# A change to a kernel

A Trainium2 kernel in Tile for eight cores. Each change is traced through the code before it is run; then its result is given, and at the end why.

## The inputs

From the reference program:

~~~python
kernel_name = 'mk_xattn_ffn_d1_seqx_r2_d8ec2c'
~~~

The reference program's inputs, by name, type and shape, before any split over the cores:

~~~text
x: bfloat16 [8, 100, 512]
ctx_1024: bfloat16 [8, 722, 512]
L0_xattn_in_proj_w: bfloat16 [1536, 512]
L0_xattn_in_proj_b: bfloat16 [1536]
L0_xattn_out_proj_w: bfloat16 [512, 512]
L0_xattn_out_proj_b: bfloat16 [512]
L0_xattn_wq: bfloat16 [512, 512]
L0_xattn_bq: bfloat16 [512]
L0_xattn_wk: bfloat16 [512, 512]
L0_xattn_bk: bfloat16 [512]
L0_xattn_wv: bfloat16 [512, 512]
L0_xattn_bv: bfloat16 [512]
L0_xattn_w1: bfloat16 [2048, 512]
L0_xattn_b1: bfloat16 [2048]
L0_xattn_w2: bfloat16 [512, 2048]
L0_xattn_b2: bfloat16 [512]
L0_xattn_g1: bfloat16 [512]
L0_xattn_be1: bfloat16 [512]
L0_xattn_g2: bfloat16 [512]
L0_xattn_be2: bfloat16 [512]
L0_xattn_g3: bfloat16 [512]
L0_xattn_be3: bfloat16 [512]
L0_ffn_Wg: bfloat16 [512, 8]
L0_ffn_w1: bfloat16 [512, 2048]
L0_ffn_w2: bfloat16 [2048, 512]
~~~

## The kernel

This version passes the check below.

~~~python
from concourse import mybir
import concourse.bass as bass
BF = mybir.dt.bfloat16
F32 = mybir.dt.float32
ACT = mybir.ActivationFunctionType
ALU = mybir.AluOpType
AX = mybir.AxisListType
T = 100
M = 722
D = 512
KD = 4
EPS = 1e-05
SCALE = 1.0 / (512.0 ** 0.5)
ALL = ("core_a", "core_b", "hbm")
GROUPS = [list(range(8))]
MB = [(b * 128, 128 if b < 5 else 82) for b in range(6)]
ROWS = [
    ("a", "in_proj_b", 12),
    ("g", "g1", 4),
    ("g", "out_proj_b", 4),
    ("b", "bv", 4),
    ("b", "be1", 4),
    ("b", "g2", 4),
    ("b", "be2", 4),
    ("c", "b1", 2),
    ("c", "b2", 4),
    ("c", "be2c", 4),
    ("c", "g3", 4),
    ("c", "be3", 4),
]
def input_shard_spec():
    return {
        "x": (ALL, None, None),
        "ctx_1024": (ALL, None, None),
        "L0_xattn_out_proj_w": (("core_a", "core_b"), None),
        "L0_xattn_wq": (None, ("core_a", "core_b")),
        "L0_xattn_wk": (None, "hbm"),
        "L0_xattn_wv": (ALL, None),
        "L0_xattn_w1": (ALL, None),
        "L0_xattn_b1": (ALL,),
        "L0_xattn_w2": (None, ALL),
    }
def kernel(tc, ins, outs):
    E = mybir.EngineType
    with (
        tc.sbuf_pool(name="sb", bufs=1) as sb,
        tc.psum_pool(name="ps", bufs=1) as ps,
        tc.manual_schedule(engines={E.PE, E.Pool, E.DVE, E.Activation, E.SP}),
    ):
        body(tc, ins, outs[0], sb, ps)
def body(tc, ins, out, sb, ps):
    nc = tc.nc
    V, S, G, PE, SP = nc.vector, nc.scalar, nc.gpsimd, nc.tensor, nc.sync
    def tile(shape, dt, name):
        return sb.tile(shape, dt, name=name)
    def acc(name):
        return (
            ps.tile([128, 512], F32, name=name + "A", tag="accA", bufs=1)[:, 0:256],
            ps.tile([128, 512], F32, name=name + "B", tag="accB", bufs=1)[:, 0:256],
        )
    def mm(name, dt=F32):
        return ps.tile([128, 512 if dt == F32 else 1024], dt, name=name, tag="mm", bufs=3)
    def pre(name, dt=F32):
        return ps.tile([128, 512 if dt == F32 else 1024], dt, name=name, tag="pre", bufs=2)
    def pair(p):
        return p[:, 0 : 2 * T].rearrange("p (a b) -> p a b", a=2)
    def W(nm):
        return ins["L0_xattn_" + nm]
    def after(dma, ins_):
        tc.add_manual_dep(dma.ins, ins_.ins.name, mybir.DependencyInfo(mybir.DependencyClass.Sync, mybir.DependencyReason.DATA), reason="dma order")
    ident = tile([128, 128], BF, "ident")
    G.memset(ident[:], 0.0)
    G.affine_select(out=ident[:], in_=ident[:], compare_op=ALU.not_equal, fill=1.0, base=0,
                    pattern=[[-1, 128]], channel_multiplier=1)
    warm = tile([128, 128], BF, "warm")
    V.memset(warm[:], 0.0)
    mhalf = tile([128, 1], F32, "mhalf")
    V.memset(mhalf[:], -0.5)
    ones1 = tile([1, T], BF, "ones1")
    V.memset(ones1[:], 1.0)
    x_sb = tile([T, D], BF, "x_sb")
    SP.dma_start(out=x_sb[:], in_=ins["x"].rearrange("b t d -> (b t) d"))
    inw = W("in_proj_w").rearrange("(m k p) d -> m p k d", m=3, p=128)
    wq_s = tile([128, KD, D], BF, "wq_s")
    for h in range(2):
        SP.dma_start(out=wq_s[:, 2 * h : 2 * h + 2, :], in_=inw[0][:, 2 * h : 2 * h + 2, :])
    vecs, row, nrow = {}, {}, {}
    bq_x = tile([128, KD], BF, "bq_x")
    def load_vecs(grp, names, eng):
        if grp not in vecs:
            n = sum(c for g, _, c in ROWS if g == grp)
            vecs[grp], nrow[grp] = tile([128, 128], BF, "vecs" + grp), n
            G.memset(vecs[grp][:], 0.0)
            r = 0
            for g, nm, c in ROWS:
                if g == grp:
                    row[nm] = (grp, r, c)
                    r += c
        for nm in names:
            _, r, c = row[nm]
            d = eng.dma_start(out=vecs[grp][r : r + c, :], in_=W(nm.removesuffix("c")).rearrange("(r c) -> r c", c=128))
        return d
    wo_sh = tile([128, D], BF, "wo_sh")
    SP.dma_start(out=wo_sh[:], in_=W("out_proj_w")[:, :])
    wk_s = tile([128, KD, D], BF, "wk_s")
    tab = tile([1, 1], F32, "tab")
    tab_done = S.copy(tab[:], mhalf[0:1, :])
    after(load_vecs("a", ["in_proj_b"], S), tab_done)
    S.dma_start(out=wk_s[:, :, 0:256], in_=inw[1][:, :, 0:256])
    half = nc.sync.partition_id() % 2
    wv_s = tile([128, KD, 256], BF, "wv_s")
    SP.dma_start(out=wv_s[:], in_=inw[2][:, :, bass.ds(half * 256, 256)])
    SP.dma_start(out=wk_s[:, :, 256:512], in_=inw[1][:, :, 256:512])
    load_vecs("g", ["g1", "out_proj_b"], SP)
    wk_sh = tile([128, KD, 256], BF, "wk_sh")
    SP.dma_start(out=wk_sh[:], in_=W("wk").rearrange("(p k) d -> p k d", p=128))
    wq_c = tile([128, KD, 128], BF, "wq_c")
    SP.dma_start(out=wq_c[:], in_=W("wq").rearrange("(p k) d -> p k d", p=128))
    wv_sh = tile([64, D], BF, "wv_sh")
    SP.dma_start(out=wv_sh[:], in_=W("wv")[:, :])
    w1_sh = tile([128, 2, D], BF, "w1_sh")
    mem = tile([128, 6, D], BF, "mem")
    ctx = ins["ctx_1024"].rearrange("b m d -> (b m) d")
    wg = tile([128, KD, 8], BF, "wg")
    def spare(nm):
        return ps.tile([128, 512], F32, name=nm, tag="dum", bufs=1)
    dum = {"t": spare("dum0")}
    def keep(n, w=512):
        for _ in range(n):
            PE.matmul(dum["t"][:, 0:w], warm[:], warm[:, 0:1].to_broadcast([128, w]), start=True, stop=True)
    keep(6)
    mc = tile([1, 128], BF, "mc")
    ec = tile([1, 8, 128], BF, "ec")
    m1 = [tile([128, 128], BF, "m1%d" % h) for h in range(2)]
    e1 = [tile([128, 8, 128], BF, "e1%d" % h) for h in range(2)]
    m2a = tile([128, 258], BF, "m2a")
    e2a = tile([128, 8, 258], BF, "e2a")
    m2b = tile([128, 256], BF, "m2b")
    e2b = tile([128, 8, 256], BF, "e2b")
    m3 = tile([128, KD * 256], BF, "m3")
    e3 = tile([128, 8, KD * 256], BF, "e3")
    m5 = tile([128, 2], BF, "m5")
    e5 = tile([128, 8, 2], BF, "e5")
    m4 = [tile([128, D], BF, "m4%d" % h) for h in range(2)]
    e4 = [tile([128, 8, D], BF, "e4%d" % h) for h in range(2)]
    PIECES = [(0, 128), (128, 128), (256, 160), (416, 96)]
    fin = [tile([T, w], BF, "fin%d" % i) for i, (_, w) in enumerate(PIECES)]
    eo = [tile([T, 8, 256], BF, "eo%d" % i) for i in range(2)]
    pairs = {"c": (ec, mc), "1a": (e1[0], m1[0]), "1b": (e1[1], m1[1]), "2a": (e2a, m2a), "2b": (e2b, m2b), "3": (e3, m3),
             "5": (e5, m5), "4a": (e4[0], m4[0]), "4b": (e4[1], m4[1]), **{"o%d" % i: (eo[o // 256][:, :, o % 256 : o % 256 + w], fin[i]) for i, (o, w) in enumerate(PIECES)}}
    order = list(pairs)
    with tc.collective(replica_groups=GROUPS, shared_outs=[e[:] for e, _ in pairs.values()], sems=len(pairs)) as cc:
        def bcast(nm):
            dst, src = pairs[nm]
            i = order.index(nm)
            inc = cc.remote_dma_broadcast_einops(dst[:], src[:], remote_sem=cc.sems[i], repeat="R p f -> S p R f")
            cc.wait_inc(cc.sems[i], inc, acquire=[dst[:]])
        vT_f, vT_b = {}, {}
        def load_cols(grp, f32=True):
            n = nrow[grp]
            p = mm("vps" + grp, BF)
            PE.transpose(p[:, 0:n], vecs[grp][0:n, :], ident[0:n, 0:n])
            if f32:
                vT_f[grp] = tile([128, n], F32, "vTf" + grp)
                V.tensor_copy(vT_f[grp][:], p[:, 0:n])
            vT_b[grp] = tile([128, n], BF, "vTb" + grp)
            (S.copy if f32 else V.tensor_copy)(vT_b[grp][:], p[:, 0:n])
        def vT(nm, k):
            g, r, _ = row[nm]
            return vT_f[g][:, r + k : r + k + 1]
        def vB(nm, k):
            g, r, _ = row[nm]
            return vT_b[g][:, r + k : r + k + 1]
        def rows(p, nm, start, stop=False):
            g, r, _ = row[nm]
            for k in range(KD):
                PE.matmul(p(k), ident[:, r + k : r + k + 1].to_broadcast([128, T]), vecs[g][:, :],
                          start=start(k), stop=stop and k == KD - 1)
        def stat_tiles(nm, n=2):
            st = tile([T, n + 1, 6], F32, "st" + nm)
            G.memset(st[:, n, :], 0.0)
            G.memset(st[:, n, 2:3], D * EPS)
            return st, tile([T, 2], F32, "mv" + nm), tile([T, 1], F32, "rs" + nm)
        def scale_eps(t, l):
            V.tensor_scalar(out=t[0][:, 2, 2:3], in0=l, scalar1=D * EPS, scalar2=l, op0=ALU.mult, op1=ALU.mult)
        def stats_second(st, mv, rs, src, i=1):
            V.bn_stats(st[:, i, :], src)
            V.bn_aggr(mv[:], st[:].rearrange("p a b -> p (a b)"))
            G.tensor_tensor(out=rs[:], in0=mv[:, 1:2], in1=mhalf[0:T, :], op=ALU.pow)
        def stats(srcs, t):
            st, mv, rs = t
            V.bn_stats(st[:, 0, :], srcs[0])
            stats_second(st, mv, rs, srcs[1])
            return mv, rs
        def center(srcs, mv, gain, nm):
            n = tile([T, D], BF, "n" + nm)
            for h in range(2):
                c = slice(h * 256, (h + 1) * 256)
                V.scalar_tensor_tensor(out=n[:, c], in0=srcs[h], scalar=mv[:, 0:1], in1=gain[:, c], op0=ALU.subtract, op1=ALU.mult)
            return n
        def diag(rs, nm):
            dr = tile([T, T], BF, "dr" + nm)
            S.activation(out=dr[:], in_=ident[0:T, 0:T], func=ACT.Copy, scale=rs[:])
            return dr
        def scale_T(n, dr, nm, pT=None, then=None):
            dst = tile([128, KD, T], BF, "T" + nm)
            pT = pT or [mm("pT%s%d" % (nm, h)) for h in range(2)]
            for k in range(KD):
                PE.matmul(pT[k // 2][:, (k % 2) * T : (k % 2 + 1) * T], n[:, k * 128 : (k + 1) * 128], dr[:], start=True, stop=True)
            if then:
                then()
            copy2(dst, pT[0], pT[1])
            return dst
        def gain_rows(nm, dt=BF):
            p = pre("p" + nm)
            rows(lambda k: p[0:T, k * 128 : (k + 1) * 128], nm, lambda k: k == 0, True)
            t = tile([T, D], dt, "rows_" + nm)
            S.copy(t[:], p[0:T, :])
            return t
        def copy2(dst, p0, p1):
            V.tensor_copy(dst[:, 0:2, :], pair(p0))
            S.copy(dst[:, 2:4, :], pair(p1))
        def proj_T(lhs, rhs, nm, scale, bias=None):
            dst = tile([128, KD, T], BF, nm)
            for h in range(2):
                p = mm("p%s%d" % (nm, h))
                for j in range(2):
                    o = 2 * h + j
                    for k in range(KD):
                        PE.matmul(p[:, j * T : (j + 1) * T], lhs(k, o), rhs[:, k, :], start=(k == 0), stop=(k == KD - 1))
                if bias is not None:
                    V.scalar_tensor_tensor(out=dst[:, 2 * h : 2 * h + 2, :], in0=pair(p), scalar=scale,
                                           in1=bias[:, 2 * h : 2 * h + 2].unsqueeze(2).to_broadcast([128, 2, T]),
                                           op0=ALU.mult, op1=ALU.add)
                elif h == 0:
                    V.tensor_scalar(out=dst[:, 0:2, :], in0=pair(p), scalar1=scale, scalar2=None, op0=ALU.mult)
                else:
                    S.mul(dst[:, 2:4, :], pair(p), scale)
            return dst
        mv0, rs0 = stats([x_sb[:, 0:256], x_sb[:, 256:512]], stat_tiles("0"))
        G.dma_start(out=bq_x[:], in_=W("bq").rearrange("(p k) -> p k", k=KD))
        load_vecs("b", ["bv", "be1"], G)
        G.dma_start(out=w1_sh[:], in_=W("w1").rearrange("(k p) d -> p k d", p=128))
        load_vecs("b", ["g2", "be2"], G)
        wqT = tile([128, KD, D], BF, "wqT")
        def wq_T(h, i, p):
            for j in range(2):
                for kk in range(2):
                    b = 2 * i + j
                    PE.transpose(p[:, j * 256 + kk * 128 : j * 256 + kk * 128 + 128], wq_s[:, 2 * h + kk, b * 128 : (b + 1) * 128], ident[:])
            (V.tensor_copy if h == 1 else S.copy)(wqT[:, 2 * i : 2 * i + 2, h * 256 : (h + 1) * 256],
                                                  p[:, 0:512].rearrange("p (a b) -> p a b", a=2))
        t_n = tile([T, D], BF, "t_n")
        V.tensor_scalar(out=t_n[:], in0=x_sb[:], scalar1=mv0[:, 0:1], scalar2=rs0[:], op0=ALU.subtract, op1=ALU.mult)
        wq_T(0, 0, mm("pwq00", BF))
        wq_T(0, 1, mm("pwq01", BF))
        wq_T(1, 0, mm("pwq10", BF))
        tT = tile([128, KD, T], BF, "tT")
        pt = [ps.tile([128, 1024], BF, name="ptT%d" % h, tag="acc" + "AB"[h], bufs=1) for h in range(2)]
        for k in range(KD):
            PE.transpose(pt[k // 2][:, (k % 2) * T : (k % 2 + 1) * T], t_n[:, k * 128 : (k + 1) * 128], ident[0:T, 0:T])
        copy2(tT, pt[0], pt[1])
        wq_T(1, 1, pre("pwq11", BF))
        pwo = pre("pwo", BF)
        for k in range(KD):
            PE.transpose(pwo[:, k * 128 : (k + 1) * 128], wo_sh[:, k * 128 : (k + 1) * 128], ident[:])
        woT = tile([128, KD, 128], BF, "woT")
        S.copy(woT[:], pwo[:, 0:512].rearrange("p (k f) -> p k f", k=KD))
        load_cols("a")
        qT = proj_T(lambda k, o: wqT[:, k, o * 128 : (o + 1) * 128], tT, "qT", 1.0, vT_f["a"][:, 0:KD])
        pb = pre("pb")
        def b_part(b):
            for k in range(KD):
                PE.matmul(pb[:, b * 128 : (b + 1) * 128], wv_s[:, k, b * 128 : (b + 1) * 128], woT[:, k, :],
                          start=(k == 0), stop=(k == KD - 1))
        b_part(0)
        b_part(1)
        V.tensor_copy(m1[0][:], pb[:, 0:128])
        bcast("1a")
        S.copy(m1[1][:], pb[:, 128:256])
        bcast("1b")
        gT = proj_T(lambda k, o: wk_s[:, k, o * 128 : (o + 1) * 128], qT, "gT", SCALE)
        pcr = pre("pcr")
        for k in range(KD):
            PE.matmul(pcr[0:1, 0:128], vB("in_proj_b", 8 + k), woT[:, k, :], start=(k == 0), stop=(k == KD - 1))
        mc_done = S.copy(mc[:], pcr[0:1, 0:128])
        bcast("c")
        st1, st2, st3, st4 = [stat_tiles(nm, 3 if nm == "3" else 2) for nm in "1234"]
        d = SP.dma_start(out=mem[:, 0:3, :], in_=ctx[0:384, :].rearrange("(k p) d -> p k d", p=128))
        after(d, mc_done)
        load_cols("g")
        g1c = tile([128, KD], F32, "g1c")
        V.tensor_copy(g1c[:, 0:2], vT_f["g"][:, 0:2])
        V.tensor_scalar(out=g1c[:, 2:4], in0=vT_f["g"][:, 2:4], scalar1=-1.0, scalar2=None, op0=ALU.mult)
        psc = mm("psc")
        for k in range(KD):
            PE.matmul(psc[0:T, 0:T], gT[:, k, :], tT[:, k, :], start=(k == 0), stop=(k == KD - 1))
        pa = pre("pa")
        for k in range(KD):
            PE.matmul(pa[:, 0:256], wq_c[:, k, :], wk_sh[:, k, :], start=(k == 0), stop=(k == KD - 1))
        for j in range(2):
            for k in range(KD):
                PE.matmul(pa[:, 256 + j : 257 + j], wk_sh[:, k, j * 128 : (j + 1) * 128], bq_x[:, k : k + 1],
                          start=(k == 0), stop=(k == KD - 1))
        nmx = tile([T, 1], F32, "nmx")
        V.tensor_reduce(out=nmx[:], in_=psc[0:T, 0:T], axis=AX.X, op=ALU.max, negate=True)
        p_sb = tile([T, T], BF, "p_sb")
        rsum = tile([T, 1], F32, "rsum")
        S.activation(out=p_sb[:], in_=psc[0:T, 0:T], func=ACT.Exp, bias=nmx[:], accum_out=rsum[:])
        m2_done = S.copy(m2a[:], pa[:, 0:258])
        bcast("2a")
        d = SP.dma_start(out=mem[:, 3:5, :], in_=ctx[384:640, :].rearrange("(k p) d -> p k d", p=128))
        after(d, m2_done)
        SP.dma_start(out=mem[0:82, 5, :], in_=ctx[640:722, :])
        w2_sh = tile([128, KD, 256], BF, "w2_sh")
        SP.dma_start(out=w2_sh[:], in_=W("w2").rearrange("(k p) d -> p k d", p=128))
        SP.dma_start(out=wg[:], in_=ins["L0_ffn_Wg"].rearrange("(k p) d -> p k d", p=128))
        f1 = tile([128, KD, 2048], BF, "f1")
        f1_src = ins["L0_ffn_w1"].rearrange("(k p) f -> p k f", p=128)
        SP.dma_start(out=f1[:, 0:2, 0:256], in_=f1_src[:, 0:2, 0:256])
        load_vecs("c", ["b1", "b2", "be2c", "g3", "be3"], G)
        ptn = pre("ptn")
        PE.matmul(ptn[0:T, :], ident[0:T, 0:T], t_n[:], start=True, stop=False)
        ppt = mm("ppt", BF)
        PE.transpose(ppt[0:T, 0:T], p_sb[:], ident[0:T, 0:T])
        rows(lambda k: ptn[0:T, k * 128 : (k + 1) * 128], "out_proj_b", lambda k: False)
        pT = tile([T, T], BF, "pT")
        V.tensor_copy(pT[:], ppt[0:T, 0:T])
        dl = tile([T, T], BF, "dl")
        V.tensor_scalar(out=dl[:], in0=ident[0:T, 0:T], scalar1=rsum[:], scalar2=None, op0=ALU.mult)
        sT = tile([128, KD, T], BF, "sT")
        pst = [mm("psT%d" % h) for h in range(2)]
        for k in range(KD):
            PE.matmul(pst[k // 2][:, (k % 2) * T : (k % 2 + 1) * T], t_n[:, k * 128 : (k + 1) * 128], pT[:], start=True, stop=True)
        PE.matmul(ptn[0:T, :], ones1[:], ec[:, 0::2, :], start=False, stop=True)
        copy2(sT, pst[0], pst[1])
        tnb = tile([T, D], BF, "tnb")
        S.copy(tnb[:], ptn[0:T, :])
        scale_eps(st1, rsum[:])
        a_sa = acc("a_sa")
        def sa_part(h, ks):
            for k in ks:
                PE.matmul(a_sa[h][0:T, :], sT[:, k, :], e1[k % 2][:, 4 * h + k // 2 : 4 * h + 4 : 2, :],
                          start=(k == 0), stop=False)
        for h in range(2):
            sa_part(h, (0, 2))
        for h in range(2):
            sa_part(h, (1, 3))
            PE.matmul(a_sa[h][0:T, :], dl[:], tnb[:, h * 256 : (h + 1) * 256], start=False, stop=True)
        memT = tile([128, KD, M], BF, "memT")
        def mem_T(part, h):
            p = pre("pmT%d%d" % (part, h), BF)
            o0 = 384 * part
            w = (384, 338)[part]
            for j in range(2):
                for b in range(3):
                    o, n = MB[3 * part + b]
                    c = j * w + b * 128
                    PE.transpose(p[:, c : c + n], mem[0:n, 3 * part + b, (2 * h + j) * 128 : (2 * h + j + 1) * 128], ident[0:n, 0:n])
            return memT[:, 2 * h : 2 * h + 2, o0 : o0 + w], p[:, 0 : 2 * w].rearrange("p (a b) -> p a b", a=2)
        sa = [a_sa[h][0:T, :] for h in range(2)]
        mv1, rs1 = stats(sa, st1)
        pwv = mm("pwv", BF)
        for k in range(KD):
            PE.transpose(pwv[:, k * 64 : (k + 1) * 64], wv_sh[:, k * 128 : (k + 1) * 128], ident[0:64, 0:64])
        S.copy(m2b[:], pwv[:, 0:256])
        bcast("2b")
        mT00, mT01 = mem_T(0, 0), mem_T(0, 1)
        n1 = tile([T, D], BF, "n1")
        V.tensor_scalar(out=n1[:, 0:256], in0=sa[0], scalar1=mv1[:, 0:1], scalar2=None, op0=ALU.subtract)
        S.activation(out=n1[:, 256:512], in_=sa[1], func=ACT.Identity, scale=-1.0, bias=mv1[:, 0:1])
        S.copy(*mT00)
        load_cols("b", False)
        pw1 = mm("pw1", BF)
        for k in range(KD):
            for j in range(2):
                PE.transpose(pw1[:, k * 256 + j * 128 : k * 256 + j * 128 + 128], w1_sh[:, j, k * 128 : (k + 1) * 128], ident[:])
        dr1 = tile([T, T], BF, "dr1")
        V.tensor_scalar(out=dr1[:], in0=ident[0:T, 0:T], scalar1=rs1[:], scalar2=None, op0=ALU.mult)
        bqs = tile([128, KD], F32, "bqs")
        V.tensor_scalar(out=bqs[:].rearrange("p (a b) -> p a b", a=2), in0=e2a[:, 0:2, 256:258], scalar1=SCALE, scalar2=None, op0=ALU.mult)
        x1T = tile([128, KD, T], BF, "T1")
        pT1 = [ps.tile([128, 512], F32, name="pT1%d" % h, tag="acc" + "AB"[h], bufs=1) for h in range(2)]
        for k in range(KD):
            PE.matmul(pT1[k // 3][:, (k % 3) * T : (k % 3 + 1) * T], n1[:, k * 128 : (k + 1) * 128], dr1[:], start=True, stop=True)
        V.tensor_tensor(out=x1T[:, 0:3, :], in0=pT1[0][:, 0 : 3 * T].rearrange("p (a b) -> p a b", a=3),
                        in1=g1c[:, 0:3].unsqueeze(2).to_broadcast([128, 3, T]), op=ALU.mult)
        S.activation(out=x1T[:, 3, :], in_=pT1[1][:, 0:T], func=ACT.Copy, scale=g1c[:, 3:4])
        prc = spare("prc")
        for o in range(KD):
            for k in range(KD):
                PE.matmul(prc[:, o : o + 1], e2a[:, 2 * k + o // 2, (o % 2) * 128 : (o % 2) * 128 + 128], vB("be1", k),
                          start=(k == 0), stop=(k == KD - 1))
        mT10 = mem_T(1, 0)
        rcs = tile([128, KD], F32, "rcs")
        V.scalar_tensor_tensor(out=rcs[:], in0=prc[:, 0:KD], scalar=SCALE, in1=bqs[:], op0=ALU.mult, op1=ALU.add)
        V.tensor_copy(*mT01)
        S.copy(m3[:], pw1[:])
        bcast("3")
        pr = spare("pr")
        cT = proj_T(lambda k, o: e2a[:, 2 * k + o // 2, (o % 2) * 128 : (o % 2) * 128 + 128], x1T, "cT", SCALE, rcs)
        mT11 = mem_T(1, 1)
        V.tensor_copy(*mT10)
        S.copy(*mT11)
        CH = [(0, 384), (384, 338)]
        mx = tile([T, 2], F32, "mx")
        nmx = tile([T, 2], F32, "nmx_c")
        pe = tile([T, M], BF, "pe")
        sm = tile([T, 2], F32, "sm")
        pcs = [mm("pcs%d" % c) for c in range(2)]
        def scores(c):
            o, n = CH[c]
            for k in range(KD):
                PE.matmul(pcs[c][0:T, 0:n], cT[:, k, :], memT[:, k, o : o + n], start=(k == 0), stop=(k == KD - 1))
        scores(0)
        scores(1)
        def w2_T(hh, p):
            for j in range(2):
                for kk in range(2):
                    k = 2 * hh + kk
                    c = j * 256 + kk * 128
                    PE.transpose(p[:, c : c + 128], w2_sh[:, k, j * 128 : (j + 1) * 128], ident[:])
            return p
        pw20 = w2_T(0, ps.tile([128, 1024], BF, name="pw20", tag="accA", bufs=1))
        pb1 = pre("pb1")
        for j in range(2):
            for k in range(KD):
                PE.matmul(pb1[:, j : j + 1], m3[:, k * 256 + j * 128 : k * 256 + j * 128 + 128], vB("be2", k),
                          start=(k == 0), stop=False)
            r = row["b1"][1]
            PE.matmul(pb1[:, j : j + 1], vecs["c"][:, :], ident[:, r + j : r + j + 1], start=False, stop=True)
        rows(lambda k: pr[0:T, k * 128 : (k + 1) * 128], "bv", lambda k: k == 0)
        rows(lambda k: pr[0:T, k * 128 : (k + 1) * 128], "be1", lambda k: False)
        for k in range(KD):
            PE.matmul(pr[0:T, k * 128 : (k + 1) * 128], x1T[:, k, :], ident[:, :], start=False, stop=(k == KD - 1))
        V.tensor_reduce(out=nmx[:, 0:1], in_=pcs[0][0:T, 0:384], axis=AX.X, op=ALU.max, negate=True)
        S.activation(out=pe[:, 0:384], in_=pcs[0][0:T, 0:384], func=ACT.Exp, bias=nmx[:, 0:1], accum_out=sm[:, 0:1])
        V.tensor_reduce(out=mx[:, 0:1], in_=pcs[1][0:T, 0:338], axis=AX.X, op=ALU.max, negate=True)
        V.tensor_tensor(out=nmx[:, 1:2], in0=nmx[:, 0:1], in1=mx[:, 0:1], op=ALU.min)
        V.tensor_copy(m5[:], pb1[:, 0:2])
        bcast("5")
        a0 = tile([T, 1], F32, "a0")
        S.activation(out=a0[:], in_=nmx[:, 0:1], func=ACT.Exp, bias=nmx[:, 1:2], scale=-1.0)
        S.activation(out=pe[:, 384:722], in_=pcs[1][0:T, 0:338], func=ACT.Exp, bias=nmx[:, 1:2], accum_out=sm[:, 1:2])
        da = tile([T, T], BF, "da")
        V.tensor_scalar(out=da[:], in0=ident[0:T, 0:T], scalar1=a0[:], scalar2=None, op0=ALU.mult)
        g2r = tile([T, D], BF, "rows_g2")
        pg2 = pre("pg2")
        rows(lambda k: pg2[0:T, k * 128 : (k + 1) * 128], "g2", lambda k: k == 0, True)
        peT = tile([128, 6, T], BF, "peT")
        ppe = [mm("ppe0"), mm("ppe1", BF), pre("ppe2")]
        V.tensor_copy(m4[0][:], pw20[:, 0:512])
        bcast("4a")
        for b in range(6):
            o, n = MB[b]
            i, j = (0, b) if b < 2 else (2, 0) if b == 2 else (1, b - 3)
            if b < 3:
                PE.matmul(ppe[i][:, j * T : (j + 1) * T], pe[:, o : o + n], da[:], start=True, stop=True)
            else:
                PE.transpose(ppe[i][0:n, j * T : (j + 1) * T], pe[:, o : o + n], ident[0:T, 0:T])
        V.tensor_copy(peT[:, 0:2, :], pair(ppe[0]))
        S.copy(peT[:, 2, :], ppe[2][:, 0:T])
        V.tensor_copy(peT[:, 3:5, :], pair(ppe[1]))
        V.tensor_copy(peT[0:82, 5, :], ppe[1][0:82, 2 * T : 3 * T])
        S.copy(g2r[:], pg2[0:T, :])
        rb = tile([T, D], BF, "rb")
        S.copy(rb[:], pr[0:T, :])
        dum["t"] = spare("dum1")
        f2 = tile([128, 16, D], BF, "f2")
        f2_src = ins["L0_ffn_w2"].rearrange("(k p) f -> p k f", p=128)
        a_ca = acc("a_ca")
        uT = tile([128, KD, T], BF, "uT")
        put = [mm("puT%d" % h) for h in range(2)]
        def u_part(h, bs):
            for j in range(2):
                d = 2 * h + j
                for b in bs:
                    o, n = MB[b]
                    PE.matmul(put[h][:, j * T : (j + 1) * T], mem[0:n, b, d * 128 : (d + 1) * 128], peT[0:n, b, :],
                              start=(j == 0 and b == 0), stop=(j == 1 and b == 5))
        u_part(0, (0, 1, 2))
        u_part(0, (3, 4, 5))
        u_part(1, (0, 1, 2))
        u_part(1, (3, 4, 5))
        copy2(uT, put[0], put[1])
        l2 = tile([T, 1], F32, "l2")
        V.scalar_tensor_tensor(out=l2[:], in0=sm[:, 0:1], scalar=a0[:], in1=sm[:, 1:2], op0=ALU.mult, op1=ALU.add)
        dl2 = tile([T, T], BF, "dl2")
        V.tensor_scalar(out=dl2[:], in0=ident[0:T, 0:T], scalar1=l2[:], scalar2=None, op0=ALU.mult)
        scale_eps(st2, l2[:])
        def ca_part(h, ks):
            for k in ks:
                PE.matmul(a_ca[h][0:T, :], uT[:, k, :], e2b[:, 4 * h : 4 * h + 4, k * 64 : (k + 1) * 64], start=(k == 0),
                          stop=False)
        for h in range(2):
            ca_part(h, (0, 1))
        for h in range(2):
            ca_part(h, (2, 3))
            PE.matmul(a_ca[h][0:T, :], dl2[:], rb[:, h * 256 : (h + 1) * 256], start=False, stop=True)
        ca = [a_ca[h][0:T, :] for h in range(2)]
        mv2, rs2 = stats(ca, st2)
        n2 = center(ca, mv2, g2r, "2")
        b1c = tile([128, 16], F32, "b1c")
        pw21 = w2_T(1, mm("pw21", BF))
        S.copy(m4[1][:], pw21[:, 0:512])
        bcast("4b")
        gb3 = tile([T, D], F32, "rows_g3")
        pg3 = pre("pg3")
        rows(lambda k: pg3[0:T, k * 128 : (k + 1) * 128], "g3", lambda k: k == 0, True)
        sg3 = tile([T, 1], F32, "sg3")
        S.activation(out=gb3[:], in_=pg3[0:T, :], func=ACT.Identity, accum_out=sg3[:])
        xb = tile([T, D], F32, "xb")
        xb16 = tile([T, D], BF, "xb16")
        px = pre("pxb")
        rows(lambda k: px[0:T, k * 128 : (k + 1) * 128], "be3", lambda k: k == 0)
        PE.matmul(px[0:T, :], ident[0:T, 0:T], x_sb[:], start=False, stop=True)
        sel = tile([128, KD], BF, "sel")
        r2, r3 = row["b2"][1], row["be2c"][1]
        G.tensor_tensor(out=sel[:], in0=ident[:, r2 : r2 + KD], in1=ident[:, r3 : r3 + KD], op=ALU.add)
        a_ff = acc("a_ff")
        a_fc = pre("a_fc")
        def ff_dst(d):
            return a_ff[0][0:T, d * 128 : (d + 1) * 128] if d < 2 else (a_ff[1] if d == 2 else a_fc)[0:T, 0:128]
        keep(3)
        dr2 = diag(rs2, "2")
        def add_x2():
            PE.matmul(a_ff[0][0:T, 0:256], dr2[:], n2[:, 0:256], start=True, stop=False)
            for k in (2, 3):
                PE.matmul(ff_dst(k), dr2[:], n2[:, k * 128 : (k + 1) * 128], start=True, stop=False)
            for k in range(KD):
                PE.matmul(ff_dst(k), sel[:, k : k + 1].to_broadcast([128, T]), vecs["c"][:, :], start=False, stop=False)
        x2T = scale_T(n2, dr2, "2", None, add_x2)
        b1_done = V.tensor_copy(b1c[:].rearrange("p (a b) -> p a b", a=8), e5[:, :, :])
        for ks, fs in ((slice(2, 4), slice(0, 256)), (slice(0, 4), slice(256, 1024)), (slice(0, 4), slice(1024, 2048))):
            d = SP.dma_start(out=f1[:, ks, fs], in_=f1_src[:, ks, fs])
            after(d, b1_done)
        for h in range(2):
            for a, b in ((0, 8), (8, 16)) if h == 0 else ((0, 8), (8, 12), (12, 16)):
                SP.dma_start(out=f2[:, a:b, h * 256 : (h + 1) * 256], in_=f2_src[:, a:b, h * 256 : (h + 1) * 256])
        sxb = tile([T, 1], F32, "sxb")
        S.activation(out=xb[:], in_=px[0:T, :], func=ACT.Identity, accum_out=sxb[:])
        nxm = tile([T, 1], F32, "nxm")
        G.tensor_scalar(out=nxm[:], in0=sxb[:], scalar1=-1.0 / D, scalar2=0.0, op0=ALU.mult, op1=ALU.add)
        G.tensor_scalar(out=xb16[:], in0=xb[:], scalar1=nxm[:], scalar2=1.0, op0=ALU.add, op1=ALU.mult)
        gm3 = tile([T, 1], F32, "gm3")
        G.tensor_scalar(out=gm3[:], in0=sg3[:], scalar1=1.0 / D, scalar2=0.0, op0=ALU.mult, op1=ALU.add)
        gc3 = tile([T, D], BF, "gc3")
        G.tensor_scalar(out=gc3[:], in0=gb3[:], scalar1=gm3[:], scalar2=-1.0, op0=ALU.subtract, op1=ALU.mult)
        def ffn_up(lhs, rhs, nm, bias, hooks={}):
            h = tile([128, 16, T], BF, "h" + nm)
            for q in range(8):
                p = mm("ph%s%d" % (nm, q))
                for j in range(2):
                    f = 2 * q + j
                    for k in range(KD):
                        PE.matmul(p[:, j * T : (j + 1) * T], lhs(k, f), rhs[:, k, :], start=(k == 0), stop=(k == KD - 1))
                if bias is None:
                    S.activation(out=h[:, 2 * q : 2 * q + 2, :], in_=pair(p), func=ACT.Relu)
                else:
                    for j in range(2):
                        f = 2 * q + j
                        src = p[:, j * T : (j + 1) * T]
                        if q % 2 == 0:
                            V.tensor_scalar(out=h[:, f, :], in0=src, scalar1=bias[:, f : f + 1], scalar2=0.0, op0=ALU.add, op1=ALU.max)
                        else:
                            S.activation(out=h[:, f, :], in_=src, func=ACT.Relu, bias=bias[:, f : f + 1])
                if q in hooks:
                    hooks[q]()
            return h
        def ffn_down(h, w, nm, dst, hooks={}):
            yT = tile([128, 3, T], BF, "yT" + nm)
            def back(d):
                PE.matmul(dst(d), yT[:, d, :], ident[:, :], start=False, stop=(d > 0))
                if d in hooks:
                    hooks[d]()
            for d in range(3):
                p = mm("pd%s%d" % (nm, d))
                for f in range(16):
                    PE.matmul(p[:, 0:T], w(f, d), h[:, f, :], start=(f == 0), stop=(f == 15))
                    if d > 0 and f == 10:
                        back(d - 1)
                S.copy(yT[:, d, :], p[:, 0:T])
            for f in range(16):
                PE.matmul(dst(3), h[:, f, :], w(f, 3), start=False, stop=(f == 15))
                if f == 8:
                    back(2)
            if 3 in hooks:
                hooks[3]()
        h1 = ffn_up(lambda k, f: e3[:, f // 2, k * 256 + (f % 2) * 128 : k * 256 + (f % 2) * 128 + 128], x2T, "1", b1c)
        st, mv3, rs3 = st3
        z16 = tile([T, D], BF, "z16")
        sz = tile([T, 3], F32, "sz")
        sz2 = tile([T, 1], F32, "sz2")
        def z_part(i, o, w, src):
            V.scalar_tensor_tensor(out=z16[:, o : o + w], in0=src, scalar=1.0, in1=gb3[:, o : o + w], op0=ALU.mult, op1=ALU.mult,
                                   accum_out=sz[:, i : i + 1])
        def part_a():
            V.bn_stats(st[:, 0, :], a_ff[0][0:T, :])
            z_part(0, 0, 256, a_ff[0][0:T, :])
        def part_b():
            V.bn_stats(st[:, 1, :], ff_dst(2))
            z_part(1, 256, 128, ff_dst(2))
            G.tensor_tensor(out=sz2[:], in0=sz[:, 0:1], in1=sz[:, 1:2], op=ALU.add)
        ffn_down(h1, lambda f, d: e4[d // 2][:, f // 2, (f % 2) * 256 + (d % 2) * 128 : (f % 2) * 256 + (d % 2) * 128 + 128], "1",
                 ff_dst, {1: part_a, 2: part_b})
        pn = [mm("pn%d" % h) for h in range(2)]
        for k in range(KD):
            PE.matmul(pn[k // 2][:, (k % 2) * T : (k % 2 + 1) * T], xb16[:, k * 128 : (k + 1) * 128], ident[0:T, 0:T],
                      start=(k % 2 == 0), stop=False)
        keep(5)
        keep(1, 192)
        V.bn_stats(st[:, 2, :], ff_dst(3))
        z_part(2, 384, 128, ff_dst(3))
        V.bn_aggr(mv3[:], st[:].rearrange("p a b -> p (a b)"))
        G.tensor_tensor(out=rs3[:], in0=mv3[:, 1:2], in1=mhalf[0:T, :], op=ALU.pow)
        nzm = tile([T, 1], F32, "nzm")
        V.tensor_scalar(out=nzm[:], in0=sz[:, 2:3], scalar1=sz2[:], scalar2=-1.0 / D, op0=ALU.add, op1=ALU.mult)
        zc16 = tile([T, D], BF, "zc16")
        zn = tile([T, D], F32, "zn")
        def z_neg(c):
            V.scalar_tensor_tensor(out=zn[:, c], in0=gb3[:, c], scalar=mv3[:, 0:1], in1=z16[:, c], op0=ALU.mult, op1=ALU.subtract)
        V.tensor_scalar(out=zc16[:, 0:256], in0=gc3[:, 0:256], scalar1=mv3[:, 0:1], scalar2=nzm[:], op0=ALU.mult, op1=ALU.add)
        S.activation(out=zc16[:, 256:512], in_=gc3[:, 256:512], func=ACT.Identity, scale=mv3[:, 0:1], bias=nzm[:])
        dr3 = tile([T, T], BF, "dr3")
        V.tensor_scalar(out=dr3[:], in0=ident[0:T, 0:T], scalar1=rs3[:], scalar2=None, op0=ALU.mult)
        z_neg(slice(0, 256))
        n4T = tile([128, KD, T], BF, "n4T")
        for h in range(2):
            for src in (z16, zc16):
                for k in (2 * h, 2 * h + 1):
                    PE.matmul(pn[h][:, (k % 2) * T : (k % 2 + 1) * T], src[:, k * 128 : (k + 1) * 128], dr3[:], start=False,
                              stop=(src is zc16 and k % 2 == 1))
        copy2(n4T, pn[0], pn[1])
        keep(1)
        xn = tile([T, D], F32, "xn")
        plg = pre("plg")
        top = tile([T, 8], F32, "top")
        nm0 = tile([T, 1], F32, "nm0")
        ex = tile([T, 8], F32, "ex")
        es = tile([T, 1], F32, "es")
        s12 = tile([T, 1], F32, "s12")
        den = tile([T, 1], F32, "den")
        cw = tile([T, 1], F32, "cw")
        def hook0():
            for k in range(KD):
                PE.matmul(plg[0:T, 0:8], n4T[:, k, :], wg[:, k, :], start=(k == 0), stop=(k == KD - 1))
            V.bn_stats(st4[0][:, 0, :], xn[:, 0:256])
        def hook2():
            stats_second(*st4, xn[:, 256:512])
            V.max(top[:], plg[0:T, 0:8])
        def hook5():
            V.tensor_scalar(out=nm0[:], in0=top[:, 0:1], scalar1=st4[2][:], scalar2=-1.0, op0=ALU.mult, op1=ALU.mult)
            S.activation(out=ex[:], in_=top[:], func=ACT.Exp, bias=nm0[:], scale=st4[2][:], accum_out=es[:])
        def hook7():
            V.tensor_tensor(out=s12[:], in0=ex[:, 0:1], in1=ex[:, 1:2], op=ALU.add)
            V.scalar_tensor_tensor(out=den[:], in0=es[:], scalar=1.1920929e-07, in1=s12[:], op0=ALU.mult, op1=ALU.max)
            V.reciprocal(den[:], den[:])
            V.scalar_tensor_tensor(out=cw[:], in0=s12[:], scalar=st4[2][:], in1=den[:], op0=ALU.mult, op1=ALU.mult)
        z_neg(slice(256, 512))
        V.scalar_tensor_tensor(out=xn[:], in0=zn[:], scalar=rs3[:], in1=xb[:], op0=ALU.mult, op1=ALU.subtract)
        h2 = ffn_up(lambda k, f: f1[:, k, f * 128 : (f + 1) * 128], n4T, "2", None, {0: hook0, 2: hook2, 5: hook5, 7: hook7})
        py = [pre("py0"), pre("py1"), acc("py2")[0]]
        def yd(i):
            return py[0][0:T, i * 128 : (i + 1) * 128] if i < 2 else py[i - 1][0:T, 0 : PIECES[i][1]]
        def piece(i):
            o, w = PIECES[i]
            V.scalar_tensor_tensor(out=fin[i][:], in0=yd(i), scalar=cw[:], in1=xn[:, o : o + w], op0=ALU.mult, op1=ALU.subtract)
            bcast("o%d" % i)
            if (o + w) % 256 == 0:
                SP.dma_start(out=out.rearrange("b t d -> t b d")[:, :, o + w - 256 : o + w], in_=eo[o // 256][:])
        yT2 = tile([128, 2, T], BF, "yT2")
        def back2(d):
            PE.matmul(yd(d), yT2[:, d, :], ident[:, :], start=True, stop=True)
            piece(d)
        for d in range(2):
            p = mm("pd2%d" % d)
            for f in range(16):
                PE.matmul(p[:, 0:T], f2[:, f, d * 128 : (d + 1) * 128], h2[:, f, :], start=(f == 0), stop=(f == 15))
                if d == 1 and f == 10:
                    back2(0)
            S.copy(yT2[:, d, :], p[:, 0:T])
        for i, f0, f1_ in ((2, 0, 16), (3, 0, 16)):
            o, w = PIECES[i]
            for f in range(f0, f1_):
                PE.matmul(yd(i), h2[:, f, :], f2[:, f, o : o + w], start=(f == 0), stop=(f == 15))
                if i == 2 and f == 7:
                    back2(1)
            if f1_ == 16:
                piece(i)
~~~

## The check

Each version is built for the chip and then run in the instruction-level simulator with its race detector on. The run must end, and the outputs must be finite and agree with the reference within bounds. A version can fail by a data race, a semaphore race, a deadlock, NaN or inf, wrong values, a read of memory that it has not written, or a refusal by the build. The simulator fills memory that was never written with NaN and refuses most reads of bytes that still belong to an earlier tile. Tile gives a tile its slot at its first write; tiles of one tag take their slots in the order in which the code first writes them, while other ready work may be reordered; a deadlock over slots is found when the kernel is built.

## Change 1, to the kernel above

~~~diff
--- before.py
+++ after.py
@@ -78,6 +78,10 @@
     V.memset(mhalf[:], -0.5)
     ones1 = tile([1, T], BF, "ones1")
     V.memset(ones1[:], 1.0)
+    mod4 = tile([128, 4], F32, "mod4")
+    V.tensor_reduce(out=mod4[:], in_=ident[:].rearrange("p (a j) -> p j a", j=4), axis=AX.X, op=ALU.add)
+    spread = tile([128, 512], BF, "spread")
+    V.tensor_copy(spread[:].rearrange("p (a j) -> p a j", j=4), ident[:].unsqueeze(2).to_broadcast([128, 128, 4]))
     x_sb = tile([T, D], BF, "x_sb")
     SP.dma_start(out=x_sb[:], in_=ins["x"].rearrange("b t d -> (b t) d"))
     inw = W("in_proj_w").rearrange("(m k p) d -> m p k d", m=3, p=128)
@@ -314,7 +318,8 @@
         SP.dma_start(out=mem[0:82, 5, :], in_=ctx[640:722, :])
         w2_sh = tile([128, KD, 256], BF, "w2_sh")
         SP.dma_start(out=w2_sh[:], in_=W("w2").rearrange("(k p) d -> p k d", p=128))
-        SP.dma_start(out=wg[:], in_=ins["L0_ffn_Wg"].rearrange("(k p) d -> p k d", p=128))
+        wgl = tile([128, 32], BF, "wgl")
+        SP.dma_start(out=wgl[:], in_=ins["L0_ffn_Wg"].rearrange("(p j) e -> p (j e)", p=128))
         f1 = tile([128, KD, 2048], BF, "f1")
         f1_src = ins["L0_ffn_w1"].rearrange("(k p) f -> p k f", p=128)
         SP.dma_start(out=f1[:, 0:2, 0:256], in_=f1_src[:, 0:2, 0:256])
@@ -514,6 +519,14 @@
         px = pre("pxb")
         rows(lambda k: px[0:T, k * 128 : (k + 1) * 128], "be3", lambda k: k == 0)
         PE.matmul(px[0:T, :], ident[0:T, 0:T], x_sb[:], start=False, stop=True)
+        wgp = mm("wgp")
+        for k in range(KD):
+            PE.matmul(wgp[:, k * 32 : (k + 1) * 32], spread[:, k * 128 : (k + 1) * 128], wgl[:],
+                      start=True, stop=True)
+        wgr = wgp[:, 0:128].rearrange("p (k j e) -> p k j e", k=KD, j=4)
+        V.tensor_scalar(out=wg[:], in0=wgr[:, :, 0, :], scalar1=mod4[:, 0:1], scalar2=None, op0=ALU.mult)
+        for j in range(1, 4):
+            V.scalar_tensor_tensor(out=wg[:], in0=wgr[:, :, j, :], scalar=mod4[:, j : j + 1], in1=wg[:], op0=ALU.mult, op1=ALU.add)
         sel = tile([128, KD], BF, "sel")
         r2, r3 = row["b2"][1], row["be2c"][1]
         G.tensor_tensor(out=sel[:], in0=ident[:, r2 : r2 + KD], in1=ident[:, r3 : r3 + KD], op=ALU.add)
~~~

### Trace

Step 1. The hunks, in order.
- Hunk 1 adds `mod4` (F32, [128, 4]) and `spread` (BF, [128, 512]) to the `sb` pool, and two DVE instructions that read `ident`.
- Hunk 2 replaces the direct DMA into `wg` by a DMA into the new `wgl` (BF, [128, 32]), on the same SP queue, with source view `"(p j) e -> p (j e)"`.
- Hunk 3 adds one tile `wgp` of tag `mm` (3 slots), four matmuls, and four DVE instructions that write `wg`, between the `px` matmuls and `sel`.

Step 2. Values of `mod4`. `ident[:].rearrange("p (a j) -> p j a", j=4)` has shape [128, 4, 32], and column c is a*4+j. The reduction over the last axis gives mod4[p, j] = sum over a of ident[p, 4a+j]. For p=0 the one lies at c=0, so the row is 1,0,0,0. For p=66, c=66=4*16+2, so j=2. For p=127, j=3. Hence mod4[p, j] is 1 exactly when p % 4 == j. The output is F32, so a low-precision accumulation check has nothing to object to. The bytes of `ident` come from `G.memset` and `G.affine_select`, both earlier in the code; the cross-engine read is a tracked tile dependency. Neither Pool instruction waits on DVE, so DVE only starts a little later.

Step 3. Values of `spread`. The output view is [128, 128, 4] and the input is `ident[:].unsqueeze(2).to_broadcast([128, 128, 4])`, the same shape with a zero step last. So spread[p, 4a+j] = ident[p, a], and column r is the one-hot of r // 4. All 512 columns are written. Input and output are both SBUF and start at partition 0; a repeated read element is harmless, since only the source repeats.

Step 4. The DMA. The old view `"(k p) d -> p k d"` filled [128, 4, 8], so the tensor is [512, 8]. The new view gives wgl[p, 8j+e] = Wg[4p+j, e], with 32 contiguous elements per partition: [128, 32] on both sides, the whole tile written. Does any instruction still expect the old DMA? Its return value was not used in an `after`, and the next SP loads carry no dependency on it. Apart from the new in-place fold, the only reader of `wg` is `hook0`.

Step 5. The matmuls. For k, the stationary operand is `spread[:, k * 128 : (k + 1) * 128]`, 128 by 128, and the moving operand is `wgl[:]`, 128 by 32, both BF. out[q, n] = sum over p of spread[p, 128k+q] * wgl[p, n] = wgl[(128k+q)//4, n].
- k=0, q=5: row 1, which holds Wg rows 4 to 7.
- k=2, q=66: r=322, row 80, Wg rows 320 to 323.
- k=3, q=127: r=511, row 127, Wg rows 508 to 511.

Each sum has one non-zero term, so the F32 result equals the bf16 input. The highest column is 128 of 512, within one bank.

Step 6. Four `start=True` matmuls write one bank. Does a later one spoil an earlier one? The Trainium skill's PSUM page says that the first-matmul flag clears the written bits of the bank on the touched quadrants, and leaves the data. None of the four accumulates afterwards, and the columns 0:32, 32:64, 64:96 and 96:128 are disjoint. The data of k=0 remains when k=3 starts.

Step 7. The selection. `wgr` is [128, 4, 4, 8] over columns 0:128, column k*32 + j*8 + e. The first instruction sets wg[q,k,e] = wgr[q,k,0,e]*mod4[q,0]; the loop j=1,2,3 adds the others. For q=66, k=2 the j=0 and j=1 trips leave 0, j=2 gives Wg[4*80+2]=Wg[322], which is 128*2+66, and j=3 adds 0. For q=127, k=3, j=3 gives Wg[511]. For q=0, k=0, j=0 gives Wg[0] and the rest add 0. Every result is one bf16 value plus zeros, exact after rounding. Zero times a value could make NaN only from a non-finite input; all of `wgp[:, 0:128]` was written from loaded weights.

Step 8. Legality on DVE. `in0` is the sole PSUM tensor; `in1=wg[:]` is SBUF, and the scalar is a [128, 1] F32 column. The VectorE limit of one PSUM tensor input is respected. The bf16 output goes to SBUF, so the narrow PSUM write rule does not apply. `wg` is read and written in place with the same element-for-element pattern. The four instructions form a read-after-write chain on one engine; the skill warns that draining alone does not protect such a chain, but these are ordinary tile accesses for which Tile generates the waits.

Step 9. Slots of tag `mm`. Is there a cycle? First writes near here are ppe0, ppe1, puT0, puT1, pw21, wgp, pT20, pT21, ph10. With three slots in rotation named A, B, C: ppe0 A, ppe1 B, puT0 C, puT1 A, pw21 B, wgp C, pT20 A, pT21 B, ph10 C.
- `wgp` needs puT0 released by the DVE half of `copy2(uT, put[0], put[1])`, before `ca_part` on PE.
- pT20 needs puT1 released by the ScalarE half of the same copy.
- pT21 needs pw21 released by `S.copy(m4[1][:], pw21[:, 0:512])`.
- ph10 needs the four DVE reads of `wgp`.

On DVE those reads stand after `center` and before the DVE copy of `x2T`. They wait only on the PE matmuls ahead of `scale_T`.

Step 10. Could PE be stuck before `wgp`? Its predecessor `px` needs the `pre` slot of pg2, freed by `S.copy(g2r[:], pg2[0:T, :])`; `pg3` needs ppe2, freed by `S.copy(peT[:, 2, :], ppe[2][:, 0:T])`. Neither waits on the new DVE work. ScalarE next runs `diag`, which waits for `rs2`, made from the statistics that precede the new DVE instructions. The order runs one way, without a loop.

Step 11. Collisions and neighbours. The banks are accA, accB, three mm, two pre and one dum, eight in all; `wgp` adds no tag. PE next writes a_ff in accA and accB, a different bank from the one DVE reads for `wg`. Before PE reuses the `wgp` bank at ph10, the tile release orders it.

Step 12. Space. Growth is 16 + 1024 + 64 bytes a partition before padding. The broadcast buffers and loads at the head come to about 87 KiB and the remaining tiles, with f1 and f2 at 16 KiB each, to about 83 KiB, near 170 KiB against about 208 KiB usable. This is far from the limit.

Step 13. Does the final reader see a full `wg`? `hook0` reads `wg[:, k, :]` after the second `ffn_up` starts, and the last loop trip wrote all 32 columns much earlier; the dependency DVE to PE is on a named tile.

Step 14. Weighing. No fault was found. The riskiest new access is the read of `wgp` with the in-place fold into `wg`; its index is closed by `spread[p, 4a+j] = ident[p, a]` matched with `mod4`, and its slot by the rotation of step 9. The forecast is a pass, with small doubt left for a builder check on the strided or broadcast views.

Verdict before the run: it passes the check (chance of passing: 93 in 100).

### Result

The version passed the check.

## Why change 1 passed

A near version was refused by the build:

~~~text
AssertionError: matmul: the stationary operand (lhsT) lowers to [[128, 128], [1, 32], [0, 4]], which must be a [K, M] pattern with exactly one free dimension (got 3 dims including the partition dim); slice or rearrange lhsT so its free dims merge (the compiler back end: "RHS AP can only have one free dimension")
~~~

From that version to this one:

~~~diff
--- before.py
+++ after.py
@@ -81,4 +81,6 @@
     mod4 = tile([128, 4], F32, "mod4")
     V.tensor_reduce(out=mod4[:], in_=ident[:].rearrange("p (a j) -> p j a", j=4), axis=AX.X, op=ALU.add)
+    spread = tile([128, 512], BF, "spread")
+    V.tensor_copy(spread[:].rearrange("p (a j) -> p a j", j=4), ident[:].unsqueeze(2).to_broadcast([128, 128, 4]))
     x_sb = tile([T, D], BF, "x_sb")
     SP.dma_start(out=x_sb[:], in_=ins["x"].rearrange("b t d -> (b t) d"))
@@ -520,5 +522,5 @@
         wgp = mm("wgp")
         for k in range(KD):
-            PE.matmul(wgp[:, k * 32 : (k + 1) * 32], ident[:, k * 32 : (k + 1) * 32].unsqueeze(2).to_broadcast([128, 32, 4]), wgl[:],
+            PE.matmul(wgp[:, k * 32 : (k + 1) * 32], spread[:, k * 128 : (k + 1) * 128], wgl[:],
                       start=True, stop=True)
         wgr = wgp[:, 0:128].rearrange("p (k j e) -> p k j e", k=KD, j=4)
~~~

The riskiest place is the stationary operand of the new `wgp` matmuls. Row r of the router weight must come from `wgl` row r // 4, so each column of `ident` is needed four times. The near version asked for that in the operand itself, with `ident[:, k * 32 : (k + 1) * 32].unsqueeze(2).to_broadcast([128, 32, 4])`. The build lowered it to `[[128, 128], [1, 32], [0, 4]]` and refused it: steps 1 and 0 do not merge into one free dimension. The deciding rule comes from that message.

Here `V.tensor_copy(spread[:].rearrange("p (a j) -> p a j", j=4), ...)` stores the repetition in SBUF, where the DVE accepts the broadcast read. `spread[:, k * 128 : (k + 1) * 128]` is then one unit-step run of 128 columns. The values are the same, since spread[p, 4a+j] = ident[p, a].

The rest holds as well. Column r of `spread` brings in Wg rows 4(r // 4) to 4(r // 4) + 3. Because 128k is a multiple of 4, `mod4[q, j]` picks the row with j = q % 4, which is r. The four matmuls write separate columns and none accumulates. The fold takes one PSUM tensor input an instruction and ends long before `hook0` reads `wg`.

On a chip. No chip run of this version is shown, and a pass in the simulator leaves that open.

The trace in hindsight. The forecast was right. Steps 3, 5 and 7 decided the values, and their numbers recount correctly (row 322 is 4*80+2, row 511 is 4*127+3). Step 11 is false: "PE next writes a_ff in accA and accB". After the `wgp` matmuls the code issues `keep(3)` into the dum bank, then the pT20 and pT21 matmuls of `scale_T`, and only then `add_x2`; `add_x2` also writes `a_fc`, a separate tile of tag `pre`. Step 5 gave the stationary operand's size as 128 by 128 but never asked whether its pattern has one free dimension, the point on which the near version was refused. The doubt in step 14 about builder checks on strided or broadcast views is settled for the build by this pass.

To carry over. When a matmul's stationary operand is a view with repeated or regrouped columns, work out its steps and counts and check that the free dimensions merge into one; a broadcast that a DVE copy accepts may be refused there.
